# A change to a kernel

A Trainium2 kernel in Tile. Each change is traced through the code before it is run; then its result is given, and at the end why.

## The inputs

From the reference program:

~~~python
kernel_name = 'mk_gnn_preln_d1_gnn_r8_719f78'
~~~

The reference program's inputs, by name, type and shape:

~~~text
x: float32 [12500, 128]
src: int32 [212500]
dst: int32 [212500]
edge_attr_128: float32 [212500, 128]
edge_weight1: float32 [212500, 1]
L0_gnn_Wq: float32 [128, 128]
L0_gnn_bq: float32 [128]
L0_gnn_Wk: float32 [128, 128]
L0_gnn_bk: float32 [128]
L0_gnn_Wv: float32 [128, 128]
L0_gnn_bv: float32 [128]
L0_gnn_Wo: float32 [128, 128]
L0_gnn_bo: float32 [128]
L0_gnn_lam: float32 []
~~~

## The kernel

This version passes the check below. Parts that the changes do not touch are left out, as marked.

~~~python
from contextlib import ExitStack
import concourse.bass as bass
import concourse.tile as tile
from concourse import mybir
from concourse._compat import with_exitstack
F32 = mybir.dt.float32
BF = mybir.dt.bfloat16
I32 = mybir.dt.int32
AF = mybir.ActivationFunctionType
ALU = mybir.AluOpType
AX = mybir.AxisListType
PSUM = bass.MemoryType.PSUM
DRAM = bass.MemoryType.DRAM
HEADS = 8
# ... lines 15 to 20 left out
def general_path(ctx: ExitStack, tc: tile.TileContext, x, src, dst, edge_attr,
                              edge_weight, Wq, bq, Wk, bk, Wv, bv, Wo, bo, lam, out):
    nc = tc.nc
    N, F = x.shape
    E = src.shape[0]
    P = 128
    NH = -(-N // P)
    NREST = N - (NH - 1) * P
    NPART, NFIN = 14, 7
    assert F == P and NH % NPART == 0 and NH % NFIN == 0
    J = E // P
# ... lines 32 to 38 left out
    R = 32
    LOG, ATT, DST = 24, 24, 25
    consts = ctx.enter_context(tc.tile_pool(name="consts", bufs=1))
# ... lines 42 to 52 left out
    nc.vector.tensor_scalar(ident_hi, ident, float(P), None, op0=ALU.mult)
# ... lines 54 to 57 left out
    slots = consts.tile([P, P], BF, name="slots")
    nc.gpsimd.iota(slots, pattern=[[1, P]], base=0, channel_multiplier=0,
                   allow_small_or_imprecise_dtypes=True)
# ... lines 61 to 87 left out
    with tc.tile_pool(name="wload", bufs=2) as wload, \
            tc.tile_pool(name="wps", bufs=2, space=PSUM) as wps:
# ... lines 90 to 105 left out
    with tc.tile_pool(name="prep", bufs=1) as prep:
# ... lines 107 to 135 left out
    with tc.tile_pool(name="node", bufs=2) as node, \
            tc.tile_pool(name="node_ps", bufs=2, space=PSUM) as node_ps, \
            tc.tile_pool(name="hist", bufs=4) as hist, \
            tc.tile_pool(name="hist_ps", bufs=1, space=PSUM) as hist_ps:
        for lo in range(0, NH, NPART):
# ... lines 141 to 149 left out
            for i in range(NPART):
# ... lines 151 to 153 left out
                h_ps = node_ps.tile([P, P], F32, name="h_ps")
# ... lines 155 to 157 left out
                qv_ps = node_ps.tile([P, 2, F], F32, name="qv_ps")
# ... lines 159 to 176 left out
        before = hist.tile([P, 1], F32, name="before", bufs=1)
        nc.vector.tensor_copy(before, before_ps)
        nc.vector.tensor_scalar(end, upto, before, None, op0=ALU.add)
        nc.vector.tensor_sub(start, end, degree)
    def to_rows(pool, at, shape, name):
        p = shape[0]
        a = pool.tile([P] + shape[1:], I32, name=name + "_a")
        b = pool.tile([P] + shape[1:], I32, name=name + "_b")
        c = pool.tile([P] + shape[1:], I32, name=name + "_c")
        nc.vector.tensor_scalar(a[:p], at, P - 1, 4, op0=ALU.bitwise_and, op1=ALU.logical_shift_left)
        nc.vector.tensor_scalar(b[:p], at, 7, C - 1, op0=ALU.logical_shift_right, op1=ALU.bitwise_and)
        nc.vector.tensor_scalar(c[:p], at, 11, 11, op0=ALU.logical_shift_right,
                                op1=ALU.logical_shift_left)
        nc.vector.tensor_tensor(a[:p], a[:p], b[:p], op=ALU.bitwise_or)
        nc.vector.tensor_tensor(a[:p], a[:p], c[:p], op=ALU.bitwise_or)
        return a
    with tc.tile_pool(name="work", bufs=3) as work, \
            tc.tile_pool(name="tables", bufs=3) as tables, \
            tc.tile_pool(name="edge_ps", bufs=1, space=PSUM) as edge_ps:
        whole = edge_attr[:J * P, :].rearrange("(p j) f -> p j f", p=P)
        table = start
        for j, nb, p in groups:
            ea = work.tile([P, B, F], F32, name="ea", bufs=4)
            if j < J:
                nc.sync.dma_start(ea, whole[:, j:j + nb, :])
# ... lines 202 to 225 left out
            at = work.tile([P, 2, B], F32, name="at")
# ... lines 227 to 230 left out
                same = work.tile([P, P], F32, name="same", bufs=2)
# ... lines 232 to 242 left out
            row = to_rows(work, place[:p, :nb], [p, nb], "row")
# ... lines 244 to 256 left out
            line = work.tile([P, B, R], F32, name="line")
# ... lines 258 to 263 left out
            for b in range(nb):
                put = nc.gpsimd.indirect_dma_start(
                    out=ordered, out_offset=bass.IndirectOffsetOnAxis(ap=row[:p, b:b + 1], axis=0),
                    in_=line[:p, b, :], in_offset=None)
                tc.declare_no_dep(put.ins, group="puts", reason="each edge has a row of its own")
                tc.add_to_no_dep_group("puts", put.ins)
    edges.release()
    W = 512
# ... lines 272 to 274 left out
    with tc.tile_pool(name="scan", bufs=2) as scan, \
            tc.tile_pool(name="scan_ps", bufs=2, space=PSUM) as scan_ps, \
            tc.tile_pool(name="back_ps", bufs=2, space=PSUM) as back_ps:
        last_d, last_m, last_den, last_num = None, None, None, None
        for s in range(NS):
            ls = scan.tile([P, 4, C, R], F32, name="ls", bufs=3)
            nc.sync.dma_start(ls.rearrange("p g c r -> p g (c r)"), lists[s])
            for c0 in range(0, C, NB):
# ... lines 283 to 314 left out
                keep = scan.tile([P, W], F32, name="keep")
                nc.scalar.activation(keep, fall, AF.Exp, scale=SCALE)
# ... lines 317 to 323 left out
                nc.vector.tensor_tensor_scan(den, keep, e, 0.0 if last_den is None else last_den,
                                             op0=ALU.mult, op1=ALU.add)
                nc.vector.tensor_tensor_scan(num, keep, ew, 0.0 if last_num is None else last_num,
# ... lines 327 to 330 left out
                for i, t in enumerate((m[:, 1:], den, num)):
# ... lines 332 to 338 left out
    with tc.tile_pool(name="ends", bufs=1) as ends, \
            tc.tile_pool(name="fin", bufs=2) as fin, \
            tc.tile_pool(name="fin_ps", bufs=2, space=PSUM) as fin_ps:
        valid = ends.tile([P, 4, NH], F32, name="valid")
        pen = ends.tile([P, 4, NH], F32, name="pen")
        spot = ends.tile([P, 4, NH], I32, name="spot")
        some = ends.tile([P, NH], F32, name="some")
        nc.vector.tensor_scalar(some, degree, 0.0, None, op0=ALU.is_gt)
        for g in range(4):
            s_g = fin.tile([P, NH], F32, name="s_g")
            e_g = fin.tile([P, NH], F32, name="e_g")
# ... lines 350 to 355 left out
        rows = to_rows(ends, spot, [P, 4, NH], "rows")
        for lo in range(0, NH, NFIN):
            st = fin.tile([P, NFIN, 4, 3 * R], F32, name="st", bufs=3)
            for i in range(NFIN):
                for g in range(4):
                    nc.gpsimd.indirect_dma_start(
                        out=st[:, i, g, :], out_offset=None, in_=states,
                        in_offset=bass.IndirectOffsetOnAxis(ap=rows[:, g, lo + i:lo + i + 1], axis=0))
            part = slice(lo, lo + NFIN)
            top = fin.tile([P, NFIN, LOG], F32, name="top")
# ... lines 366 to 373 left out
            sums = fin.tile([P, 2, NFIN, LOG], F32, name="sums")
            for g in range(4):
                w_g = fin.tile([P, NFIN, LOG], F32, name="w_g")
                nc.vector.tensor_sub(w_g, st[:, :, g, 0:LOG], top)
                nc.scalar.activation(w_g, w_g, AF.Exp, scale=SCALE)
                for i in range(2):
# ... lines 380 to 382 left out
                    else:
                        t_g = fin.tile([P, NFIN, LOG], F32, name="t_g")
# ... lines 385 to 388 left out
            score = fin.tile([P, NFIN, HEADS], F32, name="score")
            nc.vector.tensor_add(score, sums[:, 1, :, 0:HEADS], sums[:, 1, :, HEADS:2 * HEADS])
            nc.vector.tensor_add(score, score, sums[:, 1, :, 2 * HEADS:])
            nc.vector.tensor_mul(score, score,
                                 some[:, part, None].to_broadcast([P, NFIN, HEADS]))
            h = fin.tile([P, NFIN, F], F32, name="h")
            nc.vector.tensor_mul(h.rearrange("p n (h d) -> p (n h) d", d=DIM),
                                 v_sb[:, part, :].rearrange("p n (h d) -> p (n h) d", d=DIM),
                                 score.rearrange("p n h -> p (n h)")[:, :, None]
                                 .to_broadcast([P, NFIN * HEADS, DIM]))
            y = fin.tile([P, NFIN, F], F32, name="y")
            for i in range(0, NFIN, B):
# ... lines 401 to 404 left out
                hT = fin.tile([P, B, P], F32, name="hT")
# ... lines 406 to 410 left out
                o = fin.tile([P, B, F], F32, name="o")
# ... lines 412 to 420 left out
def ordered_path(ctx: ExitStack, tc: tile.TileContext, flag, x, src, dst, edge_attr, edge_weight,
                 Wq, bq, Wk, bk, Wv, bv, Wo, bo, lam, out):
    nc = tc.nc
    N, F = x.shape
    E = src.shape[0]
    P = 128
    NI = -(-N // P)
    NP = P * NI
    BE, JN = 512, 4
# ... lines 430 to 432 left out
    G = T - 1
    RB = 4
    RW = NB // RB
    RC = RB * BE
    EL = E - (NB - 1) * BE
    assert S * G + 1 == NB and NB % RB == 0 and EL % JN == 0
    W = 38
    K3 = 3 * W
    H3 = 3 * HEADS
    R = S * H3
    HEAD = 64
    NU, CU = NI // 2, 7
    CH = 2 * CU
    UN = 2 * P
    LAST = N // 2 - (NU - 1) * P
    assert NI % 2 == 0 and NU % CU == 0 and N % 2 == 0 and 96 <= LAST < P
    START, RATE, NEAR = round(G * BE * N / E), BE * N // E, 90
    PACE, CLOSE = BE * N / E, 60
# ... lines 451 to 453 left out
    assert all(abs(c - PACE * (s * G + FROM) - P / 2) < P / 2 - CLOSE for s, c in enumerate(CUTS))
    def parts_of(u):
        of = [(s, max(UN * u, BOUNDS[s]), min(UN * (u + 1), BOUNDS[s + 1])) for s in range(S)]
        return [(s, lo, hi) for s, lo, hi in of if lo < hi]
    def stored_at(u):
        of = parts_of(u)
# ... lines 460 to 474 left out
    consts = ctx.enter_context(tc.tile_pool(name="consts", bufs=1))
# ... lines 476 to 488 left out
    before = consts.tile([P, 1], F32, name="before")
# ... lines 490 to 511 left out
    end_bases = consts.tile([1, SP1], I32, name="end_bases")
# ... lines 513 to 517 left out
    gath = edges.enter_context(tc.tile_pool(name="gath", bufs=QQ))
    load = edges.enter_context(tc.tile_pool(name="load", bufs=2))
    pinned = {}
    def pin(inst):
        engine = str(inst.ins.engine)
        if engine in pinned:
            tc.add_manual_dep(inst.ins, pinned[engine], mybir.DependencyInfo(
                mybir.DependencyClass.NoSync, mybir.DependencyReason.DATA), reason="in order")
        pinned[engine] = inst.ins.name
        return inst
# ... lines 528 to 536 left out
    def fetch(t):
# ... lines 538 to 541 left out
        of = bass.AP(far_d.tensor, far_d.offset + lo, [[G * BE, S], [0, H3], [1, BE + 1]])
        pin(nc.sync.dma_start(far, of))
        at = [mybir.EngineType.SP] + [mybir.EngineType.Activation] * (t >= G - 2)
        loads, base_v[t] = nc.values_load_multi_w_load_instructions(
            bases[0:1, t:t + (S - 1) * G + 1:G], engines=at, min_val=0, max_val=N - 1,
            skip_runtime_bounds_check_because="the indices of nodes are below N")
# ... lines 548 to 553 left out
        at, part = block_rows(t)
# ... lines 555 to 557 left out
    def fetch_rows(t, of=range(S)):
# ... lines 559 to 562 left out
        for s in of:
            win = pin(nc.sync.dma_start(st[t]["win"][:, s, :],
                                        q3_table[bass.ds(base_v[t][s] * 3, K3), :]))
            apart(win, [term_stores[u] for u in units_of(s, t)])
    def units_of(s, t):
        at = PACE * (s * G + t)
# ... lines 569 to 571 left out
    def apart(inst, keep=()):
        tc.declare_no_dep(inst.ins, group="terms", keep=keep,
                          reason="rows of other nodes, as checked")
        tc.add_to_no_dep_group("terms", inst.ins)
    def put_terms(u, q3):
        put = pin(nc.sync.dma_start(
            q3_table[3 * u * UN:3 * (u + 1) * UN, :].rearrange("(p k) f -> p (k f)", k=6),
            q3.rearrange("p k t f -> p (k t f)")))
        apart(put)
        term_stores[u] = put.ins
# ... lines 582 to 594 left out
    def gather(g, of=range(JN), close=False):
        if g < end:
# ... lines 597 to 600 left out
            for j in of:
                at = raw_i[:, t, s, j:j + 1] if g < RAW else src_i[:, s * G + t, j:j + 1]
                rows = pin(nc.gpsimd.indirect_dma_start(
                    out=qq[:, j, :], out_offset=None, in_=x if g < RAW else q_table,
                    in_offset=bass.IndirectOffsetOnAxis(ap=at, axis=0)))
                if close or g < RAW and g * JN + j >= AHEAD:
                    tc.add_manual_dep(rows.ins, pinned[sums_of], mybir.DependencyInfo(
                        mybir.DependencyClass.Sync, mybir.DependencyReason.SCHED_ONLY),
                        reason="one for each group of nodes")
                if (g - LOOK, j) in behind:
                    tc.add_manual_dep(rows.ins, behind[g - LOOK, j], mybir.DependencyInfo(
                        mybir.DependencyClass.Sync, mybir.DependencyReason.SCHED_ONLY),
                        reason="close behind the products")
    few, sums_of = {}, str(mybir.EngineType.DVE)
    def fetch_few():
        few["i"] = consts.tile([EL, 2], I32, name="few_i")
        for i, t in enumerate((src, dst)):
            pin(nc.sync.dma_start(few["i"][:, i:i + 1], t[end * BE:, None]))
    def gather_few():
        rows = gath.tile([P, JN, F], F32, name="qq")[:EL]
        few["q"], few["ea"] = rows[:, 0:2, :], rows[:, 2, :]
# ... lines 622 to 636 left out
    with tc.tile_pool(name="prep", bufs=1) as prep, \
            tc.tile_pool(name="node", bufs=2) as node, \
            tc.tile_pool(name="prep_ps", bufs=2, space=PSUM) as prep_ps, \
            tc.tile_pool(name="node_ps", bufs=3, space=PSUM) as node_ps:
# ... lines 641 to 654 left out
        pin(nc.gpsimd.iota(of_row, pattern=[[0, JN], [0, S], [1, W]], base=1, channel_multiplier=0,
                           allow_small_or_imprecise_dtypes=True))
# ... lines 657 to 674 left out
        rest = E - (RW - 1) * RC
        lam_sb = prep.tile([RW, 1], F32, name="lam_sb")
        b_row = prep.tile([1, 3, F], F32, name="b_row")
        def load_edges():
            pin(nc.vector.memset(src_r[96:, rest:], 0))
            pin(nc.vector.memset(weight[96:, rest:], 1.0))
            pin(nc.vector.memset(dst_r[96:, 1 + rest:], N))
# ... lines 682 to 684 left out
            for i, w in enumerate((Wv, Wk, Wo)):
# ... lines 686 to 690 left out
            for i, b in enumerate((bv, bk, bo)):
# ... lines 692 to 696 left out
        def turn_edges(of, to, which=range(RB)):
# ... lines 698 to 705 left out
            return prep.tile([P, RC], BF, name="of", bufs=2)[:RW]
# ... lines 707 to 712 left out
        def edges_3(a):
            if a == 0:
                for i, lo in enumerate((1, BE, HEAD, 0)):
# ... lines 716 to 747 left out
        def biases():
            terms = prep.tile([1, 3, 3, F], BF, name="terms")
            rest = prep.tile([1, 3, F], F32, name="rest")
            pin(nc.vector.tensor_copy(terms[:, 0], b_row))
            pin(nc.vector.tensor_sub(rest, b_row, terms[:, 0]))
            pin(nc.vector.tensor_copy(terms[:, 1], rest))
            pin(nc.vector.tensor_sub(terms[:, 2], rest, terms[:, 1]))
# ... lines 755 to 764 left out
        def count(i):
# ... lines 766 to 772 left out
            batches.pop(0)
# ... lines 774 to 776 left out
            total, apart, sq = sums3[:, 0], sums3[:, 1], sums3[:, 2]
            pin(nc.vector.tensor_add(total, stats[:, :, 1], stats[:, :, 4]))
            pin(nc.vector.tensor_sub(apart, stats[:, :, 1], stats[:, :, 4]))
            pin(nc.vector.tensor_add(sq, stats[:, :, 2], stats[:, :, 5]))
            pin(nc.vector.scalar_tensor_tensor(apart, apart, F / 4.0, apart, op0=ALU.mult,
                                               op1=ALU.mult))
            pin(nc.vector.tensor_add(sq, sq, apart))
            measured.append((lo, hi, total, sq))
        def ready():
            while measured:
                lo, hi, total, sq = measured.pop(0)
# ... lines 788 to 802 left out
        def turn_h(g):
            n = len(tiles_of(g))
            h_ps = node_ps.tile([P, JN, P], F32, name="h_ps")
            for b, i in enumerate(tiles_of(g)):
# ... lines 807 to 809 left out
        def nodes_q(g):
            n = len(tiles_of(g))
            q_ps = node_ps.tile([P, JN, F], F32, name="q_ps")
# ... lines 813 to 822 left out
        def terms_of(u, half):
# ... lines 824 to 828 left out
            else:
                q3 = q3s.pop(u)
# ... lines 831 to 851 left out
        for g in range(-2, GN + max(RAW, len(new) + 1)):
# ... lines 853 to 866 left out
            elif g >= 11 and pieces:
                f, a = pieces.pop(0)
# ... lines 869 to 893 left out
    fin = ctx.enter_context(tc.tile_pool(name="fin", bufs=2))
# ... lines 895 to 902 left out
    def halves_of(ab, engine):
        pin(engine.tensor_add(ab[:, :, 0, :], ab[:, :, 0, :], ab[:, :, 1, :]))
    def inverse_of(ab):
        den = ab[:, :, 0, 0:H3]
        pin(nc.vector.tensor_scalar(den, den, 1e-30, None, op0=ALU.max))
        pin(nc.vector.reciprocal(den, den))
    def heads_of(ab, score, engine):
        den, num = ab[:, :, 0, 0:H3], ab[:, :, 0, H3:]
        pin(engine.tensor_mul(num, num, den))
        pin(engine.tensor_add(score, num[:, :, 0:HEADS], num[:, :, HEADS:2 * HEADS]))
        pin(engine.tensor_add(score, score, num[:, :, 2 * HEADS:]))
    def scores_of(ab, score):
        halves_of(ab, nc.vector)
        inverse_of(ab)
        heads_of(ab, score, nc.vector)
    class Nodes:
        def __init__(self, of):
            self.of = of
            self.n = 2 * len(of)
            self.h = self.hT = None
        def load_x(self, to=None):
            self.x = fin.tile([P, JN, F], F32, name="x_in", bufs=3) if to is None else to
            for i, u in enumerate(self.of):
                unit_in(self.x[:, 2 * i:2 * i + 2, :], u)
        def load_sums(self, to=None):
            self.ab = fin.tile([P, JN, 2, 2 * H3], F32, name="ab", bufs=3) if to is None else to
            for i, u in enumerate(self.of):
                for s, lo, hi in parts_of(u):
                    at = slice((lo - u * UN) // 2, (hi - u * UN) // 2)
                    pin(nc.sync.dma_start(
                        self.ab[at, 2 * i:2 * i + 2].rearrange("p k i c -> p k (i c)"),
                        sums[s][lo:hi].rearrange("(p k) i c -> p k (i c)", k=2)))
        def normalize(self, lo, hi):
            if lo == 0 and self.h is None:
                self.h = fin.tile([P, JN, F], F32, name="h", bufs=3)
            for b in range(lo, min(hi, self.n)):
                n = 2 * self.of[b // 2] + b % 2
                pin(nc.scalar.activation(self.h[:, b, :], self.x[:, b, :], AF.Relu,
                                         bias=shift[:, n:n + 1], scale=inv[:, n:n + 1]))
        def scores(self):
            n = self.n
            score = self.score = fin.tile([P, JN, HEADS], F32, name="score")
            scores_of(self.ab[:, :n], score[:, :n])
        def turn(self, to):
            for b in range(self.n):
                pin(nc.tensor.transpose(to[:, b, :], self.h[:, b, :], ident))
            if self.hT is None:
                self.hT = fin.tile([P, JN, P], F32, name="hT")
            pin(nc.scalar.copy(self.hT[:, :self.n], to[:, :self.n]))
        def product(self, to, bias, w):
            pin(nc.tensor.matmul(to[:, :self.n, :], ones3, bias[:, :self.n, :], start=True, stop=False))
            for b in range(self.n):
                pin(nc.tensor.matmul(to[:, b, :], self.hT[:, b, :], w, start=False,
                                     stop=(b == self.n - 1)))
        def project_v(self, to):
            self.held = self.v = to
            self.product(to, bv3, wv)
        def weigh(self, to):
            pin(nc.vector.tensor_mul(
                self.h[:, :self.n, :].rearrange("p n (h d) -> p (n h) d", d=DIM),
                to[:, :self.n, :].rearrange("p n (h d) -> p (n h) d", d=DIM),
                self.score[:, :self.n, :].rearrange("p n h -> p (n h)")[:, :, None]
                .to_broadcast([P, self.n * HEADS, DIM])))
        def project_o(self, to):
            n = self.n
            self.product(to, bo3, wo)
# ... lines 969 to 982 stand in the diff
                if u < NU - 1:
                    pin(nc.sync.dma_start(units(out, u, 1, F)[:, 0, :], y))
                else:
                    pin(nc.sync.dma_start(out[u * UN:, :].rearrange("(p k) f -> p (k f)", k=2),
                                          y[:LAST, :]))
    class Ends(Nodes):
        def __init__(self):
            self.n = SP1
# ... lines 991 to 997 stand in the diff
        def rows(self, t, s):
            return t[bass.ds(self.base[s], P)]
        def load_x(self, to, stat):
            self.x, self.stat = to, stat
            for s in range(SP1):
                pin(nc.sync.dma_start(to[:, s, :], self.rows(x, s)))
                for i in range(2):
                    pin(nc.sync.dma_start(stat[:, s, i:i + 1], self.rows(stats_d[i][:, None], s)))
        def load_sums(self, to, beyond):
            for s in range(SP1):
                pin(nc.sync.dma_start(to[:, s].rearrange("p i c -> p (i c)"),
                                      self.rows(sums[s + beyond].rearrange("n i c -> n (i c)"), s)))
        def normalize(self, lo, hi):
            for s in range(lo, hi):
                pin(nc.scalar.activation(self.h[:, s, :], self.x[:, s, :], AF.Relu,
# ... lines 1013 to 1019 stand in the diff
            pairs[t] = Nodes([todo.pop(0)[1], todo.pop(0)[1]])
    rest = sorted([u for _, u in todo] + [u for u in range(NU) if stored_at(u) is None])
    rest, whole = [Nodes(rest[i:i + 2]) for i in range(0, len(rest) - 1, 2)], Nodes(rest[-1:])
    assert whole.of[0] == NU - 1 and PACE * (SP1 * G + FROM) - CLOSE > UN * (NU - 1)
    ends = Ends()
    with tc.tile_pool(name="work", bufs=2) as work, \
            tc.tile_pool(name="scan", bufs=2) as scan, \
            tc.tile_pool(name="ps", bufs=1, space=PSUM) as ps:
        kqs, eTs, qds, ohs, lTs, prods = {}, {}, {}, {}, {}, {}
        def bank(g, i):
            if g not in kqs:
                kqs[g] = ps.tile([P, 2, JN, F], F32, name="kq_ps", bufs=2)
            return kqs[g][:, i]
        def one_hots(g):
            if g < end:
                oh = ohs[g] = work.tile([K3, BE], BF, name="oh", bufs=5)
                d = places[g // S][:K3, g % S, :]
                pin(nc.scalar.activation(d, d, AF.Abs, bias=before[:K3]))
                pin(nc.scalar.activation(oh, d, AF.Relu, bias=1.0, scale=-1.0))
        def turn(g):
            eT_ps = ps.tile([P, JN, P], F32, name="eT_ps", bufs=1)
            for j in range(JN):
                pin(nc.tensor.transpose(eT_ps[:, j, :], eas[g // S][:, g % S, j * F:(j + 1) * F], ident))
            eT = work.tile([P, JN, P], F32, name="eT", bufs=2)
            pin(nc.scalar.copy(eT, eT_ps))
            eTs[g] = eT
        def project(g):
            k_ps = bank(g, 0)
            pin(nc.tensor.matmul(k_ps, ones3, bk3, start=True, stop=False))
            for j in range(JN):
                pin(nc.tensor.matmul(k_ps[:, j, :], eTs[g][:, j, :], wk, start=False,
                                     stop=(j == JN - 1)))
            del eTs[g]
        def spread_q(g):
            s, d = g % S, st[g // S]
            qd_ps = bank(g, 1)
            for j in range(JN):
                pin(nc.tensor.matmul(qd_ps[:, j, :], ohs[g][:, j * P:(j + 1) * P],
                                     d["win"][:, s, :], start=(j == 0), stop=(j == JN - 1)))
            qds[g] = work.tile([P, JN, F], F32, name="qd")
            pin(nc.scalar.copy(qds[g], qd_ps))
            del ohs[g]
        def logits(g):
            s, t = g % S, g // S
            if s == 0:
                lTs[t] = scan.tile([P, JN, S, H3], F32, name="lT", bufs=3)
            alone = t == G - 1 and s > 2
            lo = s if alone else max(0, s - 1 + s % 2)
# ... lines 1068 to 1081 left out
        ends_ab = scan.tile([P, len(rest) * JN + 2 + SP1, 2, 2 * H3], F32, name="ends_ab", bufs=1)
# ... lines 1083 to 1085 left out
        def small(shape, name):
            return ps.tile(shape, F32, name=name, tag="small", bufs=3)
        l_end = scan.tile([R, HEAD], F32, name="l_end", bufs=1)
        nc.vector.memset(l_end, 0.0)
        def turn_logits(t):
            l_ps = small([R, P, JN], "l_ps")
# ... lines 1092 to 1099 left out
        def logits_few():
            eT_ps = small([P, EL], "few_ps")
# ... lines 1102 to 1104 left out
            k_ps = small([EL, F], "few_ps")
# ... lines 1106 to 1114 left out
            l_ps = small([H3, EL], "few_ps")
# ... lines 1116 to 1130 left out
        def spread_far(t):
            far_ps = st[t]["far_ps"] = small([R, BE], "far_ps")
            pin(nc.scalar.copy(far_ps, st[t]["far"][:, 1:]))
        def scan_back(t):
            d = st[t]
            if t < G:
                m = d["m"] = scan.tile([R, BE], F32, name="m")
                far = d["far"][:, BE:0:-1] if "far_ps" not in d else d["far_ps"][:, ::-1]
                pin(nc.vector.tensor_tensor_scan(m[:, ::-1], far, d["u"][:, ::-1],
                                                 d["head"][:, 0:1], op0=ALU.add, op1=ALU.max))
            else:
                head = st[t - 1]["head"]
                m = d["m"] = scan.tile([R, HEAD], F32, name="m_end", bufs=1)
                pin(nc.vector.tensor_sub(m, head, l_end))
        held = {}
        def other_terms(t, s):
            if s == 0 and "u" in held:
                q3 = held["q3"]
                pin(nc.vector.tensor_sub(q3[:, :, 2, :], held["q"], q3[:, :, 1, :]))
                put_terms(held["u"], q3)
                held.clear()
            if s == 0 and other_units and due_at[other_units[0]] <= t + 6:
                u = held["u"] = other_units.pop(0)
                held["q"] = work.tile([P, 2, F], F32, name="more_q", bufs=2)
                pin(nc.sync.dma_start(held["q"].rearrange("p k f -> p (k f)"),
                                      units(q_table, u, 1, F)[:, 0, :]))
            if "u" not in held:
                return
            if s == 2:
                held["q3"] = work.tile([P, 2, 3, F], BF, name="more_q3", bufs=2)
                pin(nc.scalar.copy(held["q3"][:, :, 0, :], held["q"]))
            elif s == 3:
                pin(nc.vector.tensor_sub(held["q"], held["q"], held["q3"][:, :, 0, :]))
            elif s == 4:
                pin(nc.scalar.copy(held["q3"][:, :, 1, :], held["q"]))
        def examine():
            n = 5
            seen = scan.tile([RW, n, RB], F32, name="seen", bufs=1)
            base, top, first, prev = [marks[:, i] for i in range(4)]
            pin(nc.vector.tensor_sub(seen[:, 0], top, base))
            pin(nc.vector.tensor_scalar(seen[:, 0], seen[:, 0], float(W) - 0.5, None, op0=ALU.is_gt))
            pin(nc.vector.tensor_sub(seen[:, 1], first, prev))
# ... lines 1173 to 1179 left out
            some = scan.tile([RW, 1], F32, name="some", bufs=1)
            pin(nc.vector.tensor_reduce(some, seen.rearrange("r i a -> r (i a)"), AX.X, ALU.max))
            some_ps = small([1, RW], "some_ps")
# ... lines 1183 to 1197 left out
            for i, lo in enumerate((FROM, G)):
# ... lines 1199 to 1203 left out
            pin(nc.vector.tensor_scalar(far_end[:, 0], far_end[:, 0], float(N - P), None, op0=ALU.min))
            pin(nc.vector.tensor_copy(end_bases, far_end[:, 0]))
            pin(nc.vector.tensor_reduce(found[:, 4:5], found[:, 0:4], AX.X, ALU.max))
            pin(nc.vector.tensor_copy(flag, found[:, 4:5]))
        def turn_max(t):
            d = st[t]
            n, width = (P, BE) if t < G else (HEAD // JN, HEAD)
            both = small([P, JN * (R + S)], "m_ps")
            m_ps = d["mT"] = both[:, :JN * R].rearrange("p (j r) -> p j r", j=JN)
            at, part = block_rows(t)
            d["att"] = both[:, JN * R:].rearrange("p (j s) -> p j s", j=JN)
            for j in range(JN):
                pin(nc.tensor.transpose(m_ps[:n, j, :], d["m"][:, j:width:JN], ident[:R, :R]))
            pin(nc.scalar.copy(d["att"], att_t[:, part, :].rearrange("p (s b) j -> p j s b", b=G)
                               [:, :, :, at]))
# ... lines 1219 to 1234 left out
        def weigh_powers(t):
            att = st[t]["att"][:, :, :, None]
            back = st[t]["back"]
            n = P if t < G else HEAD // JN
            pin(nc.vector.tensor_mul(back[:n, :, :, 1, :], back[:n, :, :, 0, :],
                                     att[:n].to_broadcast([n, JN, S, H3])))
        def select(t):
            at, part = block_rows(t)
            ends = ends_t[t % 2 if t < G - 1 else t - G + 3]
            pin(nc.sync.dma_start(ends[1:, :], rel_d[part].rearrange("(s b) (j p) -> s b j p", b=G, j=JN)
                                  [:, at, :, :]))
        def show_ends(t):
            sel = st[t]["sel"] = work.tile([P, JN, S, W], F32,
                                            name="sel" if t < G - 1 else "sel_end", bufs=2)
            for i in range(0, JN, 2):
                d = small([P, 2, S, W], "d_ps")
# ... lines 1251 to 1256 left out
        def to_rows(t):
            d = st[t]
            n = P if t < G else HEAD // JN
            w_ps = small([TRIO * W, S, 2 * H3], "w_ps")
            for lo, own in trios:
                at = own[0]
                for j in range(JN):
                    pin(nc.tensor.matmul(w_ps[:, own[0]:own[-1] + 1, :].rearrange("p s c -> p (s c)"),
                                         d["sel"][:n, j, lo:lo + TRIO, :].rearrange("p s w -> p (s w)"),
                                         d["back"][:n, j, at:at + len(own)].rearrange(
                                             "p s i c -> p (s i c)"),
                                         start=(at == 0 and j == 0), stop=(at > 0 and j == JN - 1)))
            rows = work.tile([TRIO * W, S, 2 * H3], F32, name="rows")
            pin(nc.scalar.copy(rows, w_ps))
            d["rows"] = rows
        def put_rows(t, of=range(S)):
            for lo, own in trios:
                for s in own:
                    if s not in of:
                        continue
                    top = (s - lo) * W
                    first = 1 if t == 0 and s > 0 else 0
                    upto = 1 if t == T - 1 and s < S - 1 else W
                    pin((nc.scalar if t >= G - 2 and s % 2 else nc.sync).dma_start(
                        sums[s][first:NP][bass.ds(base_v[t][s], upto - first), t % 2, :],
                        st[t]["rows"][top + first:top + upto, s, :]))
            if S - 1 in of:
                del st[t], base_v[t]
        def later(f, t, *more):
            if 0 <= t < T:
                f(t, *more)
        def nodes_before(t, s):
            new, old = pairs.get(t - t % 2), pairs.get(t - t % 2 - 2)
            if old and t % 2 == 0 and s == 0:
                old.weigh(old.held)
            if old and t % 2 == 0 and s == 2:
                old.project_o(small([P, JN, F], "node_ps"))
        def nodes_between(t, s):
            new, old = pairs.get(t - t % 2), pairs.get(t - t % 2 - 2)
            even = t % 2 == 0
            if new and even and s == 0:
                new.load_x()
            if new and even and s == 2:
                new.normalize(0, 2)
            if new and even and s == 3:
                new.load_sums()
                new.normalize(2, 4)
            if new and not even and s == 3:
                new.scores()
            if new and not even and s == 1:
                new.turn(small([P, JN, P], "node_ps"))
            if new and not even and s == 4:
                new.project_v(small([P, JN, F], "node_ps"))
            if old and even and s == 0:
# ... lines 1311 to 1317 stand in the diff
        last_nodes = rest + [whole, ends]
        assert len(last_nodes) == len(starts)
        late, turned = {}, {2: (0, 1), 5: (2, 3), 7: (4,)}
        def halves(n=2):
            return [gath.tile([P, JN, F], F32, name="qq") for _ in range(n)]
        def begin_rest(at):
            if at == 0:
                ends.load_bases()
            if at in turned:
                late.update(zip(turned[at], halves(len(turned[at]))))
            for r, (of, begin) in enumerate(zip(last_nodes, starts)):
                if at == begin:
                    to, of.h = halves()
                    if of is ends:
                        spare = halves(1)[0].rearrange("p j f -> p (j f)")
                        ends.beyond = spare[:, :SP1 * 4 * H3].rearrange(
                            "p (s i c) -> p s i c", s=SP1, i=2)
                        of.load_x(to, spare[:, SP1 * 4 * H3:SP1 * (4 * H3 + 2)].rearrange(
                            "p (s i) -> p s i", i=2))
                    else:
                        of.load_x(to)
                if at == begin + 2:
                    of.normalize(0, 4)
                if at == begin + 3:
                    of.hT = late[r]
                    of.turn(small([P, JN, P], "node_ps"))
        banks = []
        def hold(of, apart=False):
            if apart:
                of.held = ps.tile([P, JN, F], F32, name="eT_ps", bufs=1)
            else:
                of.held = banks.pop(0)
            of.product(of.held, bv3, wv)
        def more_banks():
            both = ps.tile([P, 2, JN, F], F32, name="kq_ps", bufs=2)
            banks.extend([both[:, 0], both[:, 1]])
        products = str(mybir.EngineType.PE)
        leaving, last_pair = pairs[G - 3], pairs[G - 1]
        fetch_rows(0)
        fetch(1)
        fetch_places(1)
        fetch_rows(1)
        one_hots(0)
        turn(0)
        project(0)
        spread_q(0)
        turn(1)
        one_hots(1)
        one_hots(2)
        for g in range(end):
# ... lines 1368 to 1377 left out
            if g + 2 < end:
                turn(g + 2)
                behind[g + 1, 2] = pinned[products]
            if s == 4:
                later(weigh_powers, t - 2)
            logits(g)
            if s == 3:
                later(powers, t - 2)
            one_hots(g + 3)
            if s == 0:
                if t > 0:
                    turn_logits(t - 1)
                later(select, t - 2)
                later(spread_far, t - 2)
            elif s == 1:
                later(scan_on, t - 1)
                later(scan_back, t - 2)
                if t == 1:
                    logits_few()
            elif s == 2:
                if t == G - 2:
                    show_ends(G - 1)
                later(turn_max, t - 2)
                fetch_places(t + 2)
            elif s == 3:
                later(show_ends, t - 2)
                fetch(t + 2)
            elif t < G - 1:
                later(to_rows, t - 2)
            ahead, k = (t + 2, s - 3) if s > 2 else (t + 1, s + 2)
            if ahead > 1:
                fetch_rows(ahead, [k])
            if g < end - 1:
                later(put_rows, t - 2 if s == 4 else t - 3, [(s + 1) % S])
            if t == G - 3 and 0 < s < 3:
                select(G - 2 + s)
            if t == G - 2 and s == 4:
                show_ends(G)
            if t == G - 1 and s == 0:
                select(G - 2)
            if t == G - 1 and s == 4:
                show_ends(G - 2)
            behind[g + 1, 3] = pinned[products]
            nodes_between(t, s)
            other_terms(t, s)
            if g == 12 * S:
                examine()
            begin_rest(g - (end - BEGIN))
            if g == end - 2:
                hold(rest[0], True)
# ... lines 1428 to 1433 stand in the diff
                    stats_d[i][UN * u:UN * (u + 2)].rearrange("(u p k) -> p u k", p=P, k=2),
                    (shift if i else inv)[:, 2 * u:2 * u + 4].rearrange("p (u k) -> p u k", k=2)))
            if g < S:
                of = units_with(g)
                pin(nc.scalar.dma_start(
                    sums[g][of[0] * UN:(of[0] + len(of)) * UN].rearrange(
                        "(n p) i c -> p n (i c)", p=P),
                    blank[:, None, :].to_broadcast([P, 2 * len(of), 2 * 2 * H3])))
        tiles = [i * JN for i in range(len(rest) + 1)]
        first, after = tiles[-1], tiles[-1] + 2
        total = after + SP1
        score = scan.tile([P, total, HEADS], F32, name="end_score", bufs=1)
        def shares(r):
            part = slice(tiles[r], tiles[r + 1])
            return ends_ab[:, part], score[:, part]
        leaving.store()
        for r, of in enumerate(rest):
# ... lines 1451 to 1541 stand in the diff
    nc = tc.nc
    given = (x, src, dst, edge_attr, edge_weight, Wq, bq, Wk, bk, Wv, bv, Wo, bo, lam, out)
    flags = ctx.enter_context(tc.tile_pool(name="flags", bufs=1))
    flag = flags.tile([1, 1], I32, name="flag")
    ordered_path(tc, flag, *given)
    other = nc.values_load(flag[0:1, 0:1], min_val=0, max_val=1)
    with tc.If(other != 0):
        general_path(tc, *given)
_INS = ['x', 'src', 'dst', 'edge_attr_128', 'edge_weight1', 'L0_gnn_Wq', 'L0_gnn_bq', 'L0_gnn_Wk',
        'L0_gnn_bk', 'L0_gnn_Wv', 'L0_gnn_bv', 'L0_gnn_Wo', 'L0_gnn_bo', 'L0_gnn_lam']
_OUTS = [((12500, 128), 'float32')]
def kernel(**inputs):
    import numpy as _np
    import concourse.bacc as _bacc
    import concourse.tile as _tile
    from concourse import mybir as _mybir
    from concourse.bass_utils import run_bass_kernel_spmd as _run
    nc = _bacc.Bacc("TRN2", target_bir_lowering=False, num_devices=1)
    arrays, args = {}, []
    for name in _INS:
        a = _np.ascontiguousarray(inputs[name])
        arrays[f"in_{name}_dram"] = a
        args.append(nc.dram_tensor(f"in_{name}_dram", a.shape, _mybir.dt.from_np(a.dtype), kind="ExternalInput").ap())
    for i, (shape, dtype) in enumerate(_OUTS):
        dt = _mybir.dt.from_np(_np.dtype(dtype))
        args.append(nc.dram_tensor(f"out_{i}_dram", shape, dt, kind="ExternalOutput").ap())
    with _tile.TileContext(nc) as tc:
        kernel_body(tc, *args)
    r = _run(nc, [arrays], core_ids=[0])
    got = tuple(r.results[0][f"out_{i}_dram"] for i in range(len(_OUTS)))
    return got[0]
~~~

## The check

Each version is built for the chip and then run in the instruction-level simulator with its race detector on. The run must end, and the outputs must be finite and agree with the reference within bounds. A version can fail by a data race, a semaphore race, a deadlock, NaN or inf, wrong values, a read of memory that it has not written, or a refusal by the build. The simulator fills memory that was never written with NaN and refuses most reads of bytes that still belong to an earlier tile. Tile gives a tile its slot at its first write; tiles of one tag take their slots in the order in which the code first writes them, while other ready work may be reordered; a deadlock over slots is found when the kernel is built.

## Change 1, to the kernel above

~~~diff
--- before.py
+++ after.py
@@ -969,14 +969,12 @@
             o = self.h[:, :n]
             self.held = to
             pin(nc.scalar.activation(o, to[:, :n], AF.Copy, scale=SLOPE))
-        def take_larger(self, apart=False):
-            o, v = self.h[:, :self.n], self.held[:, :self.n]
-            pin(nc.vector.tensor_max(o if apart else v, o, v))
-            if apart:
-                self.held = self.h
-        def add_x(self, engine):
+        def take_larger(self):
+            v = self.held[:, :self.n]
+            pin(nc.vector.tensor_max(v, self.h[:, :self.n], v))
+        def add_x(self):
             v, y = self.held[:, :self.n], self.x[:, :self.n]
-            pin(engine.tensor_add(y, v, y))
+            pin(nc.vector.tensor_add(y, v, y))
         def store(self):
             for i, u in enumerate(self.of):
                 y = self.x[:, 2 * i:2 * i + 2, :].rearrange("p k f -> p (k f)")
@@ -991,7 +989,8 @@
             self.h = self.hT = None
         def load_bases(self):
             loads, self.base = nc.values_load_multi_w_load_instructions(
-                end_bases[0:1, :], engines=[mybir.EngineType.SP], min_val=0, max_val=N - P,
+                end_bases[0:1, :], engines=[mybir.EngineType.SP, mybir.EngineType.Activation],
+                min_val=0, max_val=N - P,
                 skip_runtime_bounds_check_because="the rows of an end lie below N")
             for load_of in loads:
                 pin(load_of)
@@ -1013,7 +1012,11 @@
                                          bias=self.stat[:, s, 1:2], scale=self.stat[:, s, 0:1]))
         def store(self):
             for s in range(SP1):
-                pin(nc.sync.dma_start(self.rows(out, s), self.x[:, s, :]))
+                put = pin((nc.scalar if s % 2 else nc.sync).dma_start(self.rows(out, s),
+                                                                      self.x[:, s, :]))
+                tc.declare_no_dep(put.ins, group="ends", keep=(),
+                                  reason="rows of other ends, as checked")
+                tc.add_to_no_dep_group("ends", put.ins)
     pairs, todo = {}, sorted((stored_at(u), u) for u in range(NU) if stored_at(u) is not None)
     for t in range(0, T - 1, 2):
         if len(todo) > 1 and todo[1][0] <= t:
@@ -1311,7 +1314,7 @@
                 old.turn(small([P, JN, P], "node_ps"))
             if old and even and s == 2:
                 old.take_larger()
-                old.add_x(nc.vector)
+                old.add_x()
             if old and not even and s == 0:
                 old.store()
         starts = (0, 1, 3, 4, 6)
@@ -1428,6 +1431,7 @@
             if g == end - 1:
                 last_pair.turn(small([P, JN, P], "node_ps"))
                 more_banks()
+                hold(rest[1])
             if S <= g < S + 2 * SP1:
                 u, i = STATS[(g - S) // 2], g % 2
                 pin(nc.sync.dma_start(
@@ -1451,91 +1455,75 @@
             of.load_sums(shares(r)[0])
         ends.load_sums(ends.beyond, 1)
         halves_of(last_pair.ab, nc.gpsimd)
-        for r in range(len(rest)):
-            halves_of(shares(r)[0], nc.gpsimd)
+        halves_of(ends_ab[:, :first], nc.gpsimd)
+        halves_of(ends.beyond, nc.gpsimd)
         turn_logits(G - 1)
         inverse_of(last_pair.ab)
+        last_pair.project_v(banks.pop(0))
         scan_on(G - 1)
-        to_rows(G - 3)
-        hold(rest[1])
-        put_rows(G - 3)
-        last_pair.score = fin.tile([P, JN, HEADS], F32, name="score")
-        heads_of(last_pair.ab, last_pair.score, nc.gpsimd)
-        halves_of(ends.beyond, nc.gpsimd)
         scan_back(G - 2)
         turn_max(G - 2)
-        last_pair.project_v(banks.pop(0))
         scan_on(G)
+        scan_back(G - 1)
+        to_rows(G - 3)
+        put_rows(G - 3)
+        turn_max(G - 1)
         powers(G - 2)
-        scan_back(G - 1)
-        turn_max(G - 1)
-        weigh_powers(G - 2)
         scan_back(G)
         turn_max(G)
         powers(G - 1)
+        weigh_powers(G - 2)
         powers(G)
+        to_rows(G - 2)
+        put_rows(G - 2)
         weigh_powers(G - 1)
-        to_rows(G - 2)
-        inverse_of(shares(0)[0])
-        heads_of(*shares(0), nc.gpsimd)
+        to_rows(G - 1)
+        put_rows(G - 1)
         weigh_powers(G)
-        put_rows(G - 2)
-        for t in (G - 1, G):
-            to_rows(t)
-            put_rows(t)
+        to_rows(G)
+        put_rows(G)
+        ends.load_sums(ends_ab[:, after:], 0)
         whole.load_sums(ends_ab[:, first:after])
-        ends.load_sums(ends_ab[:, after:], 0)
-        for r in range(1, len(rest)):
-            inverse_of(shares(r)[0])
-            heads_of(*shares(r), nc.gpsimd)
+        last_pair.score = fin.tile([P, JN, HEADS], F32, name="score")
+        heads_of(last_pair.ab, last_pair.score, nc.vector)
+        last_pair.weigh(last_pair.held)
+        last_pair.turn(small([P, JN, P], "node_ps"))
         more_banks()
-        last_pair.weigh(last_pair.held)
-        for r in range(2):
-            rest[r].score = shares(r)[1]
-            rest[r].weigh(rest[r].held)
-        last_pair.turn(small([P, JN, P], "node_ps"))
-        rest[0].turn(small([P, JN, P], "node_ps"))
         hold(rest[2])
         last_pair.project_o(small([P, JN, F], "node_ps"))
-        rest[2].score = shares(2)[1]
-        rest[2].weigh(rest[2].held)
-        rest[1].turn(small([P, JN, P], "node_ps"))
-        last_pair.take_larger(True)
-        last_pair.add_x(nc.gpsimd)
-        last_pair.store()
-        rest[0].project_o(small([P, JN, F], "node_ps"))
+        inverse_of(ends_ab[:, :first])
+        heads_of(ends_ab[:, :first], score[:, :first], nc.vector)
+        for r, of in enumerate(rest):
+            of.score = shares(r)[1]
+            of.weigh(of.held)
+            of.turn(small([P, JN, P], "node_ps"))
+            if r == 0:
+                last_pair.take_larger()
+                last_pair.add_x()
+                last_pair.store()
+        for r, of in enumerate(rest):
+            of.project_o(small([P, JN, F], "node_ps"))
+            of.take_larger()
+            of.add_x()
+            of.store()
         hold(whole)
-        rest[2].turn(small([P, JN, P], "node_ps"))
-        rest[0].take_larger(True)
-        rest[0].add_x(nc.gpsimd)
-        rest[0].store()
-        rest[1].project_o(small([P, JN, F], "node_ps"))
         hold(ends, True)
-        rest[1].take_larger(True)
-        rest[1].add_x(nc.gpsimd)
-        rest[1].store()
-        rest[2].project_o(small([P, JN, F], "node_ps"))
         halves_of(ends_ab[:, first:], nc.vector)
         pin(nc.vector.tensor_add(ends_ab[:, after:, 0, :], ends_ab[:, after:, 0, :],
                                  ends.beyond[:, :, 0, :]))
         inverse_of(ends_ab[:, first:])
         heads_of(ends_ab[:, first:], score[:, first:], nc.vector)
         whole.score, ends.score = score[:, first:after], score[:, after:]
-        ends.weigh(ends.held)
-        ends.turn(small([P, JN, P], "node_ps"))
-        whole.weigh(whole.held)
-        whole.turn(small([P, JN, P], "node_ps"))
-        rest[2].take_larger()
-        rest[2].add_x(nc.vector)
-        rest[2].store()
-        ends.project_o(small([P, JN, F], "node_ps"))
-        whole.project_o(small([P, JN, F], "node_ps"))
-        ends.take_larger()
-        ends.add_x(nc.vector)
-        ends.store()
-        whole.take_larger()
-        whole.add_x(nc.vector)
-        whole.store()
+        both = (ends, whole)
+        for of in both:
+            of.weigh(of.held)
+            of.turn(small([P, JN, P], "node_ps"))
+        for of in both:
+            of.project_o(small([P, JN, F], "node_ps"))
+        for of in both:
+            of.take_larger()
+            of.add_x()
+            of.store()
 @with_exitstack
 def kernel_body(ctx: ExitStack, tc: tile.TileContext, x, src, dst, edge_attr,
                               edge_weight, Wq, bq, Wk, bk, Wv, bv, Wo, bo, lam, out):
~~~

### Trace

1. The hunks in order.
 - `take_larger` and `add_x` lose their engine and `apart` options. They touch the PSUM tile `held`, SBUF `h` and SBUF `x`.
 - `load_bases` also loads the registers on Activation, from `end_bases`.
 - `Ends.store` alternates SP and Activation queues and puts its DMAs in a no-dep group "ends"; it touches DRAM `out`.
 - `old.add_x()` loses its argument.
 - `hold(rest[1])` moves to g == end-1, using the first half of a `kq_ps` tile.
 - The tail is reordered: tags "small" (3 slots), `kq_ps` (2) and `eT_ps` (1), tile `ends_ab`, and DMAs on `sums`.

2. PSUM total. `kq_ps` is [P,2,4,128] F32, 4096 bytes, two banks, times 2 slots = 4. `eT_ps` is 512 floats, one bank. "small" has three slots of one bank. The sum is 8, the eight banks of the Trainium skill's PSUM page. No tile was added, so the total stands.

3. `take_larger` now always runs `tensor_max(v, self.h[:, :self.n], v)`. Does VectorE get two PSUM inputs? `h` comes from `fin` or `halves()` in `gath`, both SBUF; `v` is PSUM and F32. `add_x` reads PSUM `v` and SBUF `x` and writes SBUF. Each has one PSUM input and any PSUM output is four bytes wide, which the PSUM page allows. In the tail, GpSimd now runs only `halves_of` on `last_pair.ab`, `ends_ab` and `ends.beyond`, all SBUF. Legal.

4. Banks. At g = end-2, `hold(rest[0], True)` takes `eT_ps`. At end-1, `more_banks()` gives A0 and A1, and `hold(rest[1])` pops A0. In the tail, `last_pair.project_v(banks.pop(0))` pops A1. The second `more_banks()` gives B0 and B1; `hold(rest[2])` pops B0, then `hold(whole)` pops B1. `hold(ends, True)` takes `eT_ps` again. No pop finds an empty list. Each half is a 2 KiB bank, so one `start=True` cannot clear another group's bits.

5. When does `ends` get `eT_ps`? Its holder is `rest[0].held`, last read by `of.weigh(of.held)` at r = 0. `project_o` then sets `held` to a small tile. That weigh needs `heads_of(ends_ab[:, :first])`, whose inputs come from GpSimd and earlier DMAs, and nothing in `hold(ends)`. No cycle.

6. Is `rest[1].hT` ready at end-1? `starts` gives begin 1, so `turn` falls at position 4. `ends` begins at 6 and must turn at 9, so the loop must run that far for the passing kernel to have `ends.hT` at all. Position 4 is earlier. `begin_rest` also precedes the new hold in the body, so the transpose source and the SBUF `hT` exist by then.

7. The "small" slots in the tail. `turn_max(t)` puts both `mT` and `att` into one small tile, and `weigh_powers(t)` reads `att`, so the tile lives until then. New order:
 - `turn_max(G-2)` holds one.
 - `to_rows(G-3)` takes one and frees it at `nc.scalar.copy(rows, w_ps)`.
 - `turn_max(G-1)` makes two live.
 - `turn_max(G)` makes three live, before `weigh_powers(G-2)`.
 - `weigh_powers(G-2)` frees one, after which `to_rows(G-2)` needs one.
 
 Formerly `weigh_powers(G-2)` stood before `turn_max(G)`, so only two of these were live. Does three deadlock?

8. At `turn_max(G)` the occupied slots are those of G-2 and G-1. The third was last used by `w_ps` of G-3, whose Activation copy is queued before the copies of `turn_max(G-1)`. It is therefore free without any wait on `weigh_powers(G-2)`. `turn_logits(G-1)` allocates `l_ps` earlier; the scan that presumably consumes it, `scan_on(G-1)`, precedes `turn_max(G-2)`. The last reader is in omitted lines, but `d["u"]` is last needed by `scan_back(G-1)`, also before `turn_max(G)`. Slots come from a free pool, so a fixed rotation onto G-2's slot is not forced.

9. What would break step 8: a small tile allocated inside `powers`. With G-2, G-1 and G live, `powers(G-1)` would need a fourth slot before the DVE reaches `weigh_powers(G-2)`. The body of `powers` is left out. In the printed lines `mT` is already transposed and `lT` has the [P, JN, S, H3] layout, so it needs no further transpose. No printed line shows such a tile.

10. After that, `to_rows(G-2)` follows `weigh_powers(G-2)`, `to_rows(G-1)` follows `weigh_powers(G-1)`, and `to_rows(G)` follows `weigh_powers(G)`. Each finds a freed slot. The `back` tiles of G-2 and G-1 coexist before `to_rows(G-2)` in both versions, so that tag gains no pressure. `scan_back(G)` reads `st[G-1]["head"]` before `put_rows(G-1)` deletes `st[G-1]`. `scan_on(G)` still precedes `scan_back(G-1)`.

11. Node smalls. `last_pair.turn` is freed by its copy. `last_pair.project_o` lives until its `add_x`, placed after `rest[0].turn`: two live, then one. The middle trip r = 1 has one `turn` tile. The second loop closes each `project_o` with `add_x` before the next. For `both`, the two `turn` tiles are freed by copies and the two `project_o` tiles coexist. The maximum is two, within three slots.

12. In-order queues. DVE at r = 0 waits in `take_larger` for Activation's scaled copy, which waits for PE's `last_pair.project_o`, queued before the rest turns. PE's `rest[1].turn` waits for its DVE weigh, which follows `last_pair.add_x`; nothing there needs `rest[1].turn`. Activation's copies follow the same order. No loop.

13. Values in `ends_ab`. `first` is `len(rest) * JN`, and `load_sums` fills each share with four tiles over the row ranges of `parts_of`. The merged `halves_of`, `inverse_of` and `heads_of` cover exactly the union of the old shares. `halves_of(ends.beyond)` follows `ends.load_sums(ends.beyond, 1)` and precedes its use. Loads of `whole` and of the zero-offset `ends` come after `put_rows(G)`. `last_pair.score` is written before its weigh. The bytes are all produced under the names read.

14. `Ends.store` on Activation needs `self.base` there. `load_bases` now names `EngineType.Activation`, and each load is pinned. `end_bases` is written in `examine`, which calls at g = 12*S, before `begin_rest(0)` in the passing order. The form equals the two-engine loads in `fetch`. Extra registers are SP1 on Activation; the Trainium skill does not say how many there are.

15. Can two "ends" DMAs write the same rows of `out`, now that nothing orders them? Each writes P rows at `base[s]`. The cuts are a stride PACE*G apart, many units of 256 rows, and the assertion on `CUTS` keeps each inside its window. The rows differ, so no race. Earlier `rest` stores cover some of the same rows, but they are not in group "ends", so Tile's tracked write-after-write still orders them. The later `whole.store` is not in group "ends" either. Each put reads its own `x[:, s, :]` after `add_x`, a dependency on SBUF outside that group.

16. Weighing. The riskiest new access is the third live `turn_max` tile. It closes on `nc.scalar.copy(rows, w_ps)` of `to_rows(G-3)`, which frees the third slot beforehand, provided `powers` takes no small tile. The unordered `ends` stores close on disjoint windows. Nothing printed leads to a failure, so the forecast is a pass, with a deadlock over "small" as the remaining risk.

Verdict before the run: it passes the check (chance of passing: 82 in 100).

### Result

The version passed the check.

## Why change 1 passed

A near version deadlocked:

~~~text
DeadlockException: Deadlock detected!
Tile rows_24809 (needed by I-24810, InstTensorCopy from kernel.py::1273) is waiting for a slot of tag 'rows' (without tag= or offset=, a tile's tag is its name) of pool 'work' (bufs=2); all of that tag's slots are held by rows_24784, rows_24797.
If the tiles on a line above must be live at the same time, raise bufs= for their tag or give some of them another tag.
  line 1555, in kernel: with _tile.TileContext(nc) as tc:
~~~

From that version to this one:

~~~diff
--- before.py
+++ after.py
@@ -1474,12 +1474,13 @@
         powers(G - 1)
         weigh_powers(G - 2)
+        powers(G)
         to_rows(G - 2)
-        powers(G)
+        put_rows(G - 2)
         weigh_powers(G - 1)
         to_rows(G - 1)
+        put_rows(G - 1)
         weigh_powers(G)
         to_rows(G)
-        for t in (G - 2, G - 1, G):
-            put_rows(t)
+        put_rows(G)
         ends.load_sums(ends_ab[:, after:], 0)
         whole.load_sums(ends_ab[:, first:after])
~~~

The tail could most easily have broken at the `rows` tiles. `to_rows` ends with `rows = work.tile([TRIO * W, S, 2 * H3], F32, name="rows")` and `nc.scalar.copy(rows, w_ps)`, in a pool with `bufs=2`. Only the DMAs of `put_rows` read a `rows` tile out. This version puts `put_rows(G - 2)` straight after `to_rows(G - 2)` and `put_rows(G - 1)` after `to_rows(G - 1)`, so the slot of G-2 can free before the copy of G.

The near version wrote all three `to_rows` first and then `for t in (G - 2, G - 1, G):`. Its message names `rows_24809` waiting, with `rows_24784` and `rows_24797` holding both slots; these are likely G, G-1 and G-2 in some pairing. The DMAs that would free G-2 include odd `s` on `nc.scalar`, because `t >= G - 2`. `pin` orders them behind the copy of G, which is also on Activation. That copy waits for the slot and the DMA waits for the copy.

The message gives the slot rule, and the code gives the pinned order that closes the cycle. The near diff also moves `powers(G)`; the message does not point to it. The accepted order also suits the "small" slots and the PSUM banks.

On a chip. No chip run of this version is shown, and a pass in the simulator leaves that open.

The trace in hindsight. The forecast was right, but the trace never counted the `rows` tag, the place where a near order fails. Step 10 came nearest: it names the `to_rows` calls and the `back` tiles, yet not the two `rows` slots or the pinned odd-`s` DMAs on Activation. Steps 7 to 9 and 11 settle the "small" tag instead. Step 8 guessed at the reader of `l_ps`, and step 9 rested on the left-out body of `powers`; the pass settles both doubts for this build. Step 15 took the values in `end_bases` partly from left-out lines; the pass settles them only for the inputs checked.

To carry over. When a tail of pinned instructions is reordered, count each staging tag between its write and the DMA that reads it out. In such a tail with two slots, the read of at least one of the two held tiles must stand ahead of the third write on any queue they share.
